# A change to a kernel

A Trainium2 kernel in raw Bass. Each change is traced through the code before it is run; then its result is given, and at the end why.

## The inputs

From the reference program:

~~~python
kernel_name = 'mk_vit_tower_postln_d1_tok_img1024_r4_8a078d'
~~~

The reference program's inputs, by name, type and shape:

~~~text
x: float32 [16, 3, 96, 96]
L0_tok_W: float32 [768, 256]
L0_attn_ln1_g: float32 [256]
L0_attn_ln1_b: float32 [256]
L0_attn_Wqkv: float32 [256, 768]
L0_attn_bqkv: float32 [768]
L0_attn_Wo: float32 [256, 256]
L0_attn_bo: float32 [256]
L0_attn_ln2_g: float32 [256]
L0_attn_ln2_b: float32 [256]
L0_attn_W1: float32 [256, 1024]
L0_attn_b1: float32 [1024]
L0_attn_W2: float32 [1024, 256]
L0_attn_b2: float32 [256]
L0_ffn_W1: float32 [8, 256, 1024]
L0_ffn_b1: float32 [8, 1024]
L0_ffn_W2: float32 [8, 1024, 256]
L0_ffn_b2: float32 [8, 256]
L0_ffn_Wr: float32 [256, 8]
L0_ffn_br: float32 [8]
~~~

## The kernel

This version passes the check below. Parts that the changes do not touch are left out, as marked.

~~~python
from contextlib import ExitStack
import numpy as np
import concourse.bass as bass
from concourse.bass import ds
from concourse import mybir
ALU = mybir.AluOpType
ACT = mybir.ActivationFunctionType
F32 = mybir.dt.float32
BF16 = mybir.dt.bfloat16
I32 = mybir.dt.int32
AX = mybir.AxisListType.X
P = 128
IMGS, SEQ, D, H, HD = 16, 36, 256, 16, 16
TOK = IMGS * SEQ
KT = D // P
TILES = [(t, min(P, TOK - t)) for t in range(0, TOK, P)]
NT = len(TILES)
PATCH_K = 3 * 16 * 16 // P
F = 1024
FT = F // P
E = 8
PAIRS = IMGS // 2
EARLY_IMGS = 2 * P // SEQ // 2 * 2
HG = 3
GROUPS = [(o, min(HG, H - o)) for o in range(0, H, HG)]
VW = HD + 1
HB = 3 * HG
OT_AT = 2 * HB * VW
HO = 2 * HB
CH = P
NCH = (TOK - E) // CH + E
EXP_W = KT * F + FT * D
ROW_W = D + 2
EPS = 1e-5
NEG = -1e30
def const_layout():
    at, out = 0, {}
    for name, w in (("ident", P), ("headmask", 4), ("cos", NT * HD), ("sin", NT * HD), ("before", P), ("ones", P),
                    ("vmask", H * VW), ("causal", 8 * SEQ), ("id64", 64), ("tokno", NT), ("thr", E * NT),
                    ("earlier", E * E), ("chunkno", (NCH + 1) * E), ("slotno", CH), ("eidx", E)):
        out[name] = (at, at + w)
        at += w
    return out, at
def shape_constants():
# ... lines 45 to 47 left out
    def put(name, a):
        lo, hi = lay[name]
        c[:, lo:hi] = np.broadcast_to(a, (P,) + a.shape[1:]).reshape(P, hi - lo)
# ... lines 51 to 64 left out
    put("causal", np.tile(ca, (1, 8)))
    put("id64", (q[:, None] == np.arange(64)[None, :]).astype(np.float32))
    put("tokno", p[:, None] + P * np.arange(NT)[None, :] + 1.0)
    put("thr", np.tile(CH * np.arange(NT), E)[None, :])
# ... lines 69 to 73 left out
def tower(nc, xT_d, tokw_d, wqkv_d, wo_d, w1_d, w2_d, we_d, wr_d, b1_d, rows_d, cols_d, eb_d, const_d, out_d):
    ctx = ExitStack()
    with ctx:
        def sb(name, shape, dt=F32):
            return ctx.enter_context(nc.sbuf_tensor(name, shape, dt))
        def sem(name):
            return ctx.enter_context(nc.semaphore(name))
        lay, cw = const_layout()
        const = sb("const", [P, cw])
        def cst(name):
            return const[:, lay[name][0]:lay[name][1]]
        ident = cst("ident")
        xs_dram = nc.dram_tensor("chunk_rows", [(NCH + 1) * CH, ROW_W], F32, kind="Internal").ap()
        eb_dram = nc.dram_tensor("expert_bias_parts", [3, E * D], BF16, kind="Internal").ap()
        v_dram = nc.dram_tensor("v_scratch", [TOK, D], F32, kind="Internal").ap()
        RES = 2
# ... lines 90 to 92 left out
        def carve(n):
            at[0] += n
            assert at[0] <= (E - RES) * EXP_W
            return early[:, at[0] - n:at[0]]
# ... lines 97 to 115 left out
        res = sb("res", [P, NT, D])
        mid = sb("mid", [P, NT, D])
        pay = sb("pay", [P, NT, ROW_W])
        x2 = carve(NT * D).rearrange("p (i c) -> p i c", i=NT)
# ... lines 120 to 122 left out
        mv = sb("mv", [P, NT, 2])
        nw = sb("nw", [P, 4, NT])
# ... lines 125 to 130 left out
        QTW = TOK + 32
# ... lines 132 to 148 left out
        EBP = E * D // P
# ... lines 150 to 170 left out
        score = [ctx.enter_context(nc.psum_tensor(f"bank{b}{b + 1}", [P, 1024], F32)) for b in (0, 2)]
        bank = [score[b // 2][:, (b % 2) * 512:(b % 2 + 1) * 512] for b in range(4)]
        bank45 = ctx.enter_context(nc.psum_tensor("bank45", [P, 1024], F32))
        bank += [bank45[:, 0:512], bank45[:, 512:1024]]
        bank67 = ctx.enter_context(nc.psum_tensor("bank67", [P, 1024], F32))
# ... lines 176 to 187 left out
        pl = sem("pl")
# ... lines 189 to 211 left out
        oT_mm = sem("oT_mm")
        oT_ready = sem("oT_ready")
        mid_ready = sem("mid_ready")
        wo_mm = sem("wo_mm")
        x2_ready = sem("x2_ready")
        hx_ready = sem("hx_ready")
        up_mm = sem("up_mm")
# ... lines 219 to 225 left out
        eb_rest = sem("eb_rest")
        ebp_out = sem("ebp_out")
        ebr_in = sem("ebr_in")
        zero_ready = sem("zero_ready")
        rows_cleared = sem("rows_cleared")
        bf_ready = sem("bf_ready")
        logit_mm = sem("logit_mm")
        shift_ready = sem("shift_ready")
        expl_ready = sem("expl_ready")
        onehot_ready = sem("onehot_ready")
        rank_mm = sem("rank_mm")
        stat_ready = sem("stat_ready")
        row_ready = sem("row_ready")
        pay_ready = sem("pay_ready")
        meta_ready = sem("meta_ready")
        xs_out = sem("xs_out")
        x0_in = sem("x0_in")
        xe_in = sem("xe_in")
        xeT_mm = sem("xeT_mm")
        xeT_ready = sem("xeT_ready")
        perm_ready = sem("perm_ready")
        b1s_ready = sem("b1s_ready")
        w1s_ready, eup_mm, gh_ready, eh_ready = ([sem(f"{name}{s}") for s in range(2)] for name in
                                                 ("w1s_ready", "eup_mm", "gh_ready", "eh_ready"))
        ey_mm = sem("ey_mm")
        xk_ready = sem("xk_ready")
        y_room = sem("y_room")
        eout_ready = sem("eout_ready")
        store_begun = sem("store_begun")
        eout_room = sem("eout_room")
        estep = [sem(f"estep{j}") for j in range(14)]
        block = ctx.enter_context(nc.Block())
        def inverse_root(eng, link, vh, y, a, b, var):
            link(eng.tensor_scalar(vh, var, EPS, -0.5, ALU.add, ALU.mult))
            link(eng.tensor_scalar(y.bitcast(I32), vh.bitcast(I32), -0.5, float(0x5F3759DF - 0x40400000),
                                   ALU.mult, ALU.add))
            for _ in range(3):
                if y.shape[1] == 1:
                    link(eng.scalar_tensor_tensor(out=b, in0=y, scalar=y, in1=vh, op0=ALU.mult, op1=ALU.mult))
                else:
                    link(eng.tensor_tensor(a, y, y, ALU.mult))
                    link(eng.tensor_tensor(b, a, vh, ALU.mult))
                link(eng.scalar_tensor_tensor(out=y, in0=b, scalar=1.5, in1=y, op0=ALU.add, op1=ALU.mult))
        def chunks_in_use(eng):
            eng.wait_ge(meta_ready, 2)
            return eng.value_load(metai[0:1, NCH + 1:NCH + 2], min_val=1, max_val=NCH)
        @block.sync
        def _(sp):
            for k in range(PATCH_K):
                sp.dma_start(xT[:, k, :], xT_d[:, k, :]).then_inc(xt_in[k], 16)
                sp.dma_start(tokw[:, k, :], tokw_d[:, k, :]).then_inc(xt_in[k], 16)
            sp.dma_start(const[:, :], const_d).then_inc(const_in, 16)
            sp.dma_start(cols[:, :], cols_d).then_inc(const_in, 16)
            sp.dma_start(rows[:, :], rows_d.broadcast_to((P, 5 * D + E))).then_inc(rows_in, 16)
            sp.dma_start(wqkv[:, :, :], wqkv_d).then_inc(wqkv_in, 16)
# ... lines 281 to 290 left out
            for i, (t0, n) in enumerate(TILES):
                sp.wait_ge(vt_ready, i + 1)
                sp.dma_start(v_dram[t0:t0 + n, :], vt[0:n, i, :]).then_inc(vt_out[i], 16)
                if i in (2, NT - 1):
                    part = 0 if i == 2 else 1
                    lo, hi = (0, EARLY_IMGS) if part == 0 else (EARLY_IMGS, IMGS)
                    for t in range(2) if part == 0 else range(2, NT):
                        sp.wait_ge(vt_out[t], 16)
                    for j in range(HG):
                        sp.dma_start(vrep[SEQ * j:SEQ * (j + 1), lo:hi, :],
                                     v_dram.rearrange("(i k) c -> k i c", k=SEQ)[:, lo:hi, :])\
                            .then_inc(vrep_in[part], 16)
            for e in range(RES):
                sp.dma_start(we[:, e * EXP_W:(e + 1) * EXP_W], we_d[e]).then_inc(we_in[e], 16)
            sp.wait_ge(eb_split, 3)
            sp.dma_start(eb_dram.rearrange("s (p c) -> p s c", p=P), ebp[:, :, :]).then_inc(ebp_out, 16)
            sp.wait_ge(av_mm, PAIRS)
            sp.wait_ge(ebp_out, 16)
            for e in range(RES, E - 1):
                sp.dma_start(we[:, e * EXP_W:(e + 1) * EXP_W], we_d[e]).then_inc(we_in[e], 16)
            sp.wait_ge(oT_ready, PAIRS)
            sp.dma_start(ebr, eb_dram).then_inc(ebr_in, 16)
            sp.wait_ge(up_mm, 2 * FT)
# ... lines 314 to 326 left out
        def _(pe):
            def transpose_tile(l, i):
                t0, n = TILES[i]
                b = bank[(1 if l == 2 else 5) + i % 2]
                pe.wait_ge(nrm_ready[l], i + 1)
                if i >= 2:
                    pe.wait_ge(nT_ready[l], i - 1)
                for k in range(KT):
                    last = pe.transpose(b[:, k * P:k * P + n], nrm[l][0:n, i, k * P:(k + 1) * P], ident[0:n, 0:n])
                last.then_inc(nT_mm[l], 1)
            def embed(i, k):
                t0, n = TILES[i]
                last = pe.matmul(bank[i][0:n, 0:D], xT[:, k, t0:t0 + n], tokw[:, k, :],
                                 start=(k == 0), stop=(k == PATCH_K - 1))
                if k == PATCH_K - 1:
                    last.then_inc(tok_mm, 1)
# ... lines 343 to 368 left out
            def project_v(i):
                t0, n = TILES[i]
                dst = bank[6 if i == NT - 1 else 2 * (i % 2) + 1]
                for k in range(KT):
                    last = pe.matmul(dst[0:n, 0:D], nT[:, k, t0:t0 + n], wqkv[:, k, 2 * D:3 * D],
                                     start=(k == 0), stop=(k == KT - 1))
                last.then_inc(v_mm, 1)
            def turn_qk(i):
                t0, n = TILES[i]
                pe.wait_ge(rope_ready, i + 1)
                if i == 0:
                    pe.wait_ge(res_ready, NT)
                else:
                    pe.wait_ge(qT_ready, i)
                    pe.wait_ge(km_ready, i)
                for j, dst in enumerate((bank[4][:, 0:P], bank[4][:, P:2 * P], bank[7][:, 0:P], bank[4][:, 2 * P:3 * P])):
                    last = pe.transpose(dst[:, 0:n], ropec[0:n, i % 2, j * P:(j + 1) * P], ident[0:n, 0:n])
                last.then_inc(qkT_mm, 1)
            transpose_tile(0, 1)
            for i in range(NT):
                project_qk(i)
                if i < NT - 1:
                    project_v(i)
                if i + 2 < NT:
                    transpose_tile(0, i + 2)
                if i >= 1:
                    turn_qk(i - 1)
            def scores(p):
                tiles = -(-min((2 * p + 1) * SEQ + 64, TOK) // P)
                pe.wait_ge(qT_ready, tiles)
                pe.wait_ge(km_ready, tiles)
                if p == 0:
                    pe.wait_ge(mask_ready, 2)
                    pe.wait_ge(qk_ready, NT)
                    pe.wait_ge(vt_ready, NT - 1)
                if p == PAIRS - 1:
                    pe.wait_ge(qpad_ready, 1)
                if p >= 2:
                    pe.wait_ge(dif_ready, p - 1)
                for half in range(2):
                    r = slice(64 * half, 64 * half + 64)
                    for im in range(2):
                        pe.matmul(bank[2 * (p % 2) + half][64 * im:64 * im + 64, 0:8 * SEQ], id64[r, :], caus[r, :],
                                  start=True, stop=False, skip_group_check=True)
                for t in range(KT):
                    for half in range(2):
                        r = slice(64 * half, 64 * half + 64)
                        for im in range(2):
                            q0 = (2 * p + im) * SEQ
                            last = pe.matmul(bank[2 * (p % 2) + half][64 * im:64 * im + 64,
                                                                      t * 4 * SEQ:(t + 1) * 4 * SEQ],
                                             qT[r, t, q0:q0 + 64], km[r, t, :, q0:q0 + SEQ],
                                             start=False, stop=True, skip_group_check=True)
                last.then_inc(score_mm, 1)
            def turn_probs(p):
                pe.wait_ge(prob_ready, p + 1)
                if p >= 1:
                    pe.wait_ge(pT_ready, p)
                else:
                    pe.wait_ge(nT_ready[0], NT)
                    pe.wait_ge(qT_ready, NT)
                    pe.wait_ge(km_ready, NT)
                for g, (o, nh) in enumerate(GROUPS):
                    last = pe.transpose(bank45[0:nh * SEQ, g * P:(g + 1) * P],
                                        prob[:, p % 2, o * SEQ:(o + nh) * SEQ], ident)
                last.then_inc(pT_mm, 1)
            def values(p):
                pe.wait_ge(pT_ready, p + 1)
                pe.wait_ge(vb_ready, p + 2)
                if p == 0:
                    pe.wait_ge(vt_ready, NT)
                if 1 <= p < PAIRS - 1:
                    pe.wait_ge(on_ready, p)
                    pe.wait_ge(oT_ready, p)
                for g, (o, nh) in enumerate(GROUPS):
                    dst = bank[(4 if p == PAIRS - 1 else 6) + g // 3][:, 0:2 * HB * VW].rearrange("p (i n) -> p i n", i=2)
                    last = pe.matmul(dst[:, :, (g % 3) * HG * VW:(g % 3 + 1) * HG * VW], pT[0:nh * SEQ, p % 2, g, :],
                                     vb[0:nh * SEQ, 2 * p:2 * p + 2, o:o + HG, :].rearrange("p i o c -> p i (o c)"),
                                     start=True, stop=True)
                last.then_inc(av_mm, 1)
            def turn_out(p):
                pe.wait_ge(on_ready, p + 1)
                if p == PAIRS - 1:
                    pe.wait_ge(oT_ready, p)
                for k in range(KT):
                    last = pe.transpose(bank[6 + k][:, OT_AT:OT_AT + P], on[:, p % 2, k * P:(k + 1) * P], ident)
                last.then_inc(oT_mm, 1)
            def out_proj(i):
                t0, n = TILES[i]
                if i == 0:
                    pe.wait_ge(mlp_in, 64)
                    pe.wait_ge(dif_ready, PAIRS)
                if i == 3:
                    pe.wait_ge(pT_ready, PAIRS)
                pe.wait_ge(oT_ready, -(-(t0 + n) // (2 * SEQ)))
                for k in range(KT):
                    last = pe.matmul(bank[i][0:n, 0:D], oT[:, k, t0:t0 + n], wo[:, k, :],
                                     start=(k == 0), stop=(k == KT - 1))
                last.then_inc(wo_mm, 1)
            project_v(NT - 1)
            scores(0)
            scores(1)
            turn_qk(NT - 1)
            scores(2)
            turn_probs(0)
            for p in range(2, PAIRS):
                if p >= 3:
                    scores(p)
                    turn_out(p - 3)
                turn_probs(p - 1)
                values(p - 2)
            out_proj(0)
            out_proj(1)
            turn_out(PAIRS - 3)
            turn_probs(PAIRS - 1)
            values(PAIRS - 2)
            values(PAIRS - 1)
            out_proj(2)
            turn_out(PAIRS - 2)
            turn_out(PAIRS - 1)
            out_proj(3)
            for i in range(3):
                transpose_tile(1, i)
            out_proj(4)
            HT = TOK // 2
            half_tiles = [-(-HT * (s + 1) // P) for s in range(2)]
            for s in range(2):
                pe.wait_ge(nT_ready[1], half_tiles[s])
                for j in range(FT):
                    q = s * FT + j
                    if q == 0:
                        pe.wait_ge(x2_ready, NT)
                    if q == FT - 3:
                        for i in range(half_tiles[0], NT):
                            transpose_tile(1, i)
                    if q >= 4:
                        pe.wait_ge(hid_ready, q - 3)
                    for k in range(KT):
                        last = pe.matmul(bank[q % 4][:, 0:HT], w1[:, k, j * P:(j + 1) * P],
                                         nT[:, k, s * HT:(s + 1) * HT], start=(k == 0), stop=(k == KT - 1))
                    last.then_inc(up_mm, 1)
            for i, (t0, n) in enumerate(TILES):
                pe.wait_ge(hid_ready, FT if t0 + n <= HT else 2 * FT)
                if i == 1:
                    pe.wait_ge(nT_ready[1], NT)
                for j in range(FT):
                    last = pe.matmul(bank[(4 + i) % 8][0:n, 0:D], hidT[:, j, t0:t0 + n], w2[:, j, :],
                                     start=(j == 0), stop=(j == FT - 1))
                last.then_inc(down_mm, 1)
            def logits(i):
                t0, n = TILES[i]
                if i == 0:
                    pe.wait_ge(rows_in, 16)
                pe.matmul(bank[3][0:n, i * E:(i + 1) * E], cst("ones")[0:1, 0:n], rows[0:1, 5 * D:],
                          start=True, stop=False)
                pe.wait_ge(nT_ready[2], i + 1)
                for k in range(KT):
                    last = pe.matmul(bank[3][0:n, i * E:(i + 1) * E], nT[:, k, t0:t0 + n], wr[:, k, :],
                                     start=False, stop=(k == KT - 1))
                return last
            transpose_tile(2, 0)
# ... lines 530 to 536 left out
            for i in range(NT + 1):
                for j in range(min(i + 1, NT)):
                    last = pe.matmul(bank[4][:, i * E:(i + 1) * E], beforeb[:, :] if j == i else onesb[:, :],
                                     onehotb[:, j, :], start=(j == 0), stop=(j == min(i, NT - 1)))
            last.then_inc(rank_mm, 1)
            def turn_rows(c):
                pe.wait_ge(xe_in, 16 * c)
                for k in range(KT):
                    last = pe.transpose(bank[5][:, k * P:(k + 1) * P], xe[:, k * P:(k + 1) * P], ident)
                last.then_inc(xeT_mm, 1)
            def expert_up(c, first=False):
                pe.wait_ge(xeT_ready, c + 1)
                for s in range(2):
                    pe.wait_ge(w1s_ready[s], c + 1)
                    if not first:
                        pe.wait_ge(gh_ready[s], c)
                    for j in range(4):
                        for k in range(KT):
                            at = (2 * s + k) * 512 + j * P
                            last = pe.matmul(bank[s][:, j * P:(j + 1) * P], w1s[:, at // D, at % D:at % D + P],
                                             xeT[:, k, :], start=(k == 0), stop=(k == KT - 1))
                    last.then_inc(eup_mm[s], 1)
            def expert_down(done, e, dst=bank[6], last_chunk=False):
                hidden, ready = (gh, gh_ready) if last_chunk else (eh, eh_ready)
                pe.wait_ge(ready[0], done)
                if not last_chunk:
                    pe.wait_ge(y_room, done)
                pe.matmul(dst[:, 0:D], onesb[0:3, :], ebr[:, ds(e * D, D)], start=True, stop=False)
                for j in range(FT):
                    if j == 4:
                        pe.wait_ge(ready[1], done)
                    last = pe.matmul(dst[:, 0:D], hidden[:, j, :], we[:, ds(e * EXP_W + KT * F + j * D, D)],
                                     start=False, stop=(j == FT - 1))
                last.then_inc(ey_mm, 1)
            pe.wait_ge(perm_ready, 1)
# ... lines 572 to 578 left out
            def expert_of(c):
                return pe.value_load(metai[0:1, ds(c, 1)], min_val=0, max_val=E - 1)
            pe.wait_ge(ebr_in, 16)
            for e in range(E):
                pe.wait_ge(we_in[e], 16)
            expert_up(0, first=True)
            turn_rows(1)
            expert_up(1)
            turn_rows(2)
            expert_down(1, expert_of(0))
            with pe.Fori(2, NCH) as c:
                with pe.If(c < n_chunks):
                    expert_up(c)
                    turn_rows(c + 1)
                    expert_down(c, expert_of(c - 1))
            expert_down(n_chunks, expert_of(n_chunks - 1), bank[7], last_chunk=True)
        @block.vector
        def _(v):
            count = [0]
            def link(ins):
                count[0] += 1
                ins.then_inc(dve, 1)
                v.wait_ge(dve, count[0])
            def stats(src, i):
                n = TILES[i][1]
                link(v.bn_stats(bst[0:n, i, :], src[0:n, i, :]))
                v.bn_aggr(mv[0:n, i, :], bst[0:n, i, :]).then_inc(stat_ready, 1)
            seen = [0]
            def normalise(l, src, lo, hi):
                seen[0] += hi - lo
                v.wait_ge(stat_ready, seen[0])
                vh, y, a, b = (nw[:, j, lo:hi] for j in range(4))
                inverse_root(v, link, vh, y, a, b, mv[:, lo:hi, 1])
                for i in range(lo, hi):
                    n = TILES[i][1]
                    v.tensor_scalar(nrm[l][0:n, i, 0:D], src[0:n, i, :], mv[0:n, i, 0:1], nw[0:n, 1, i:i + 1],
                                    ALU.subtract, ALU.mult).then_inc(nrm_ready[l], 1)
            def empty_qk(i):
                n = TILES[i][1]
                v.wait_ge(qk_mm, i + 1)
                if i == 0:
                    v.wait_ge(rows_in, 16)
                if i >= 2:
                    v.wait_ge(ropec_ready, i - 1)
                v.tensor_tensor(qk[0:n, i % 2, :], bank[2 * (i % 2)][0:n, :], rows[0:n, 0:2 * D],
                                ALU.add).then_inc(qk_ready, 1)
            def empty_v(i):
                n = TILES[i][1]
                src = bank[6 if i == NT - 1 else 2 * (i % 2) + 1]
                v.wait_ge(v_mm, i + 1)
                v.tensor_tensor(vt[0:n, i, :], src[0:n, 0:D], rows[0:n, 2 * D:3 * D],
                                ALU.add).then_inc(vt_ready, 1)
            def rotate(i):
                n = TILES[i][1]
                v.wait_ge(qk_ready, i + 1)
                if i >= 2:
                    v.wait_ge(rope_ready, i - 1)
                q4 = qk[0:n, i % 2, :].rearrange("p (h a c) -> p h a c", a=2, c=HD // 2)
                s4 = ropes[0:n, i % 2, :].rearrange("p (h a c) -> p h a c", a=2, c=HD // 2)
                sn = cst("sin")[0:n, i * HD:(i + 1) * HD].rearrange("p (o a c) -> p o a c", o=1, a=2)
                for a in range(2):
                    last = v.tensor_tensor(s4[:, :, a, :], q4[:, :, 1 - a, :],
                                           sn[:, :, a, :].broadcast_to((n, 2 * H, HD // 2)), ALU.mult)
                last.then_inc(ropes_ready, 1)
            def mask_keys(i):
                t0, n = TILES[i]
                v.wait_ge(qkT_mm, i + 1)
                src = bank[7][:, 0:n].rearrange("p (o n) -> p o n", o=1).broadcast_to((P, 4, n))
                hm = cst("headmask").rearrange("p (h o) -> p h o", o=1).broadcast_to((P, 4, n))
                v.tensor_tensor(km[:, 0, :, t0:t0 + n], src, hm, ALU.mult).then_inc(km_ready, 1)
            link(v.memset(mv[:, :, :], 1.0))
            link(v.memset(onehotb[:, :, :], 0.0))
            for lo, hi in ((0, 1), (1, 3), (3, NT)):
                for i in range(lo, hi):
                    v.wait_ge(res_ready, i + 1)
                    stats(res, i)
                normalise(0, res, lo, hi)
            v.wait_ge(const_in, 32)
            for i in range(NT):
                empty_qk(i)
                if i < NT - 1:
                    empty_v(i)
                rotate(i)
                if i >= 1:
                    mask_keys(i - 1)
            empty_v(NT - 1)
            def soft_in(p):
                v.wait_ge(score_mm, p + 1)
                if p >= 2:
                    v.wait_ge(prob_ready, p - 1)
                s4 = score[p % 2][:, :].rearrange("p (b n) -> p b n", b=2)[:, :, 0:8 * SEQ]\
                    .rearrange("p b (h k) -> p b h k", k=SEQ)
                link(v.tensor_reduce(mx[:, p % 2, :].rearrange("p (b h) -> p b h", b=2), s4, AX, ALU.max))
                v.tensor_tensor(dif[:, p % 2, :].rearrange("p (b h k) -> p b h k", b=2, k=SEQ), s4,
                                mx[:, p % 2, :].rearrange("p (b h o) -> p b h o", b=2, o=1)
                                .broadcast_to((P, 2, 8, SEQ)), ALU.subtract).then_inc(dif_ready, 1)
            def soft_out(p):
                v.wait_ge(av_mm, p + 1)
                if p >= 2:
                    v.wait_ge(oT_mm, p - 1)
                o4 = (bank45 if p == PAIRS - 1 else bank67)[:, :].rearrange("p (b n) -> p b n", b=2)[:, :, 0:2 * HB * VW]\
                    .rearrange("p b (i o c) -> p b i o c", i=2, c=VW)
                for im in range(2):
                    r = slice(64 * im, 64 * im + 64)
                    last = v.reciprocal(rinv[r, p % 2, :].rearrange("p (b h) -> p b h", b=2), o4[r, :, im, :, HD])
                link(last)
                for im in range(2):
                    r = slice(64 * im, 64 * im + 64)
                    last = v.tensor_tensor(
                        on[r, p % 2, :].rearrange("p (b o c) -> p b o c", b=2, c=HD), o4[r, :, im, :, 0:HD],
                        rinv[r, p % 2, :].rearrange("p (b h o) -> p b h o", b=2, o=1)
                        .broadcast_to((64, 2, HB, HD)), ALU.mult)
                last.then_inc(on_ready, 1)
            def add_x2(i):
                n = TILES[i][1]
                v.wait_ge(wo_mm, i + 1)
                v.wait_ge(mid_ready, i + 1)
                v.tensor_tensor(x2[0:n, i, :], bank[i][0:n, 0:D], mid[0:n, i, :], ALU.add).then_inc(x2_ready, 1)
                v.wait_ge(x2_ready, i + 1)
                stats(x2, i)
            soft_in(0)
            mask_keys(NT - 1)
            for p in range(1, PAIRS + 2):
                if p < PAIRS:
                    soft_in(p)
                if p == PAIRS:
                    add_x2(0)
                    add_x2(1)
                if p >= 2:
                    soft_out(p - 2)
            add_x2(2)
            normalise(1, x2, 0, 3)
            for i in range(3, NT):
                add_x2(i)
            normalise(1, x2, 3, NT)
            v.wait_ge(rows_cleared, 16)
            for lo, hi in ((0, NT - 2), (NT - 2, NT - 1), (NT - 1, NT)):
                for i in range(lo, hi):
                    n = TILES[i][1]
                    v.wait_ge(down_mm, i + 1)
                    v.wait_ge(hx_ready, i + 1)
                    link(v.tensor_tensor(mid[0:n, i, :], bank[(4 + i) % 8][0:n, 0:D], res[0:n, i, :], ALU.add))
                    stats(mid, i)
                normalise(2, mid, lo, hi)
            lgb = [P, NT, E]
            v.tensor_copy(pay[:, :, D + 1], cst("tokno")).then_inc(pay_ready, 1)
            v.wait_ge(logit_mm, 1)
            full = NT - 1
            last_n = TILES[full][1]
            lgp = bank[3][:, 0:NT * E].rearrange("p (i e) -> p i e", e=E)
            link(v.tensor_reduce(lmax[:, :], lgp, AX, ALU.max))
            top = lmax[:, :].rearrange("p (i o) -> p i o", o=1).broadcast_to(lgb)
            link(v.tensor_tensor(first[:, :, :], lgp, top, ALU.is_equal))
            v.tensor_tensor(lg[:, :, :], lgp, top, ALU.subtract).then_inc(shift_ready, 1)
            eidx = cst("eidx").rearrange("p (o e) -> p o e", o=1).broadcast_to(lgb)
            link(v.scalar_tensor_tensor(out=first[:, :, :], in0=first[:, :, :], scalar=-float(E), in1=eidx,
                                        op0=ALU.mult, op1=ALU.add))
            link(v.tensor_reduce(row[:, :], first[:, :, :], AX, ALU.min))
            chosen = row[:, :].rearrange("p (i o) -> p i o", o=1).broadcast_to(lgb)
# ... lines 738 to 741 left out
            v.wait_ge(expl_ready, 1)
            link(v.tensor_reduce(gate[:, :], lg[:, :, :], AX, ALU.add))
            v.reciprocal(pay[:, :, D], gate[:, :]).then_inc(pay_ready, 1)
            v.wait_ge(rank_mm, 1)
# ... lines 746 to 748 left out
            link(v.tensor_tensor(t5, counts.broadcast_to((P, E, NT)), cst("thr").rearrange("p (e j) -> p e j", e=E),
                                 ALU.is_gt))
            link(v.tensor_reduce(cnt[:, 1, :], t5, AX, ALU.add))
            t8 = tmp[:, 0:E * E].rearrange("p (a b) -> p a b", a=E)
            link(v.tensor_tensor(t8, cnt[:, 1, :].rearrange("p (o e) -> p o e", o=1).broadcast_to((P, E, E)),
                                 cst("earlier").rearrange("p (a b) -> p a b", a=E), ALU.mult))
            link(v.tensor_reduce(cnt[:, 3, :], t8, AX, ALU.add))
            link(v.scalar_tensor_tensor(out=first[:, :, :],
                                        in0=cnt[:, 3, :].rearrange("p (o e) -> p o e", o=1).broadcast_to(lgb),
                                        scalar=float(CH), in1=ranks, op0=ALU.mult, op1=ALU.add))
            link(v.tensor_tensor(first[:, :, :], first[:, :, :], onehot[:, :, :], ALU.mult))
            link(v.tensor_reduce(row[:, :], first[:, :, :], AX, ALU.add))
            v.tensor_copy(rowi[:, :], row[:, :]).then_inc(row_ready, 1)
# ... lines 762 to 769 left out
            link(v.tensor_reduce(meta[:, :], tc, AX, ALU.add))
            v.tensor_scalar(metai[:, 0:NCH + 1], meta[:, :], float(E - 1), None, ALU.min).then_inc(meta_ready, 1)
            v.tensor_copy(metai[:, NCH + 1:NCH + 2], cnt[:, 2, E - 1:E]).then_inc(meta_ready, 1)
            n_chunks = chunks_in_use(v)
            def keep_rows(c):
                v.wait_ge(xeT_mm, c + 1)
                v.tensor_copy(xeT[:, :, :].rearrange("p k n -> p (k n)"), bank[5][:, 0:2 * P]).then_inc(xeT_ready, 1)
                v.tensor_copy(xk[:, ds(((c + 1) % 4) * ROW_W, ROW_W)], xe).then_inc(xk_ready, 1)
            def keep_hidden(done, before=None):
                for s in range(2):
                    v.wait_ge(gh_ready[s], done)
                    if before is not None and s == 0:
                        v.wait_ge(ey_mm, before)
                    v.tensor_copy(eh[:, 4 * s:4 * s + 4, :], gh[:, 4 * s:4 * s + 4, :]).then_inc(eh_ready[s], 1)
            def step(j, done, ins):
                ins.then_inc(estep[j], 1)
                v.wait_ge(estep[j], done)
            def finish(done, b=0):
                kept = (done % 4) * ROW_W
                at_step = [0]
                z, st = ez[b], est[:, b, :]
                def link_step(ins):
                    step(at_step[0], done, ins)
                    at_step[0] += 1
# ... lines 794 to 796 left out
                v.scalar_tensor_tensor(out=z, in0=bank[6 + b][:, 0:D], scalar=xk[:, ds(kept + D, 1)],
                                       in1=xk[:, ds(kept, D)], op0=ALU.mult, op1=ALU.add).then_inc(y_room, 1)
                v.wait_ge(y_room, done + 1)
                link_step(v.bn_stats(st[:, 0:6], z))
# ... lines 801 to 803 left out
                v.scalar_tensor_tensor(out=eti[:, b:b + 1], in0=xk[:, ds(kept + D + 1, 1)], scalar=-1.0,
                                       in1=st[:, 12:13], op0=ALU.add, op1=ALU.add).then_inc(eout_ready, 1)
                v.tensor_scalar(eout[b], z, st[:, 6:7], st[:, 9:10], ALU.subtract, ALU.mult).then_inc(eout_ready, 1)
            v.sem_inc(y_room, 1)
            v.sem_inc(eout_room, 1)
# ... lines 809 to 825 left out
        def _(a):
            def keep_tokens(i):
                n = TILES[i][1]
                a.wait_ge(tok_mm, i + 1)
                a.activation(res[0:n, i, :], bank[i][0:n, 0:D], ACT.Copy).then_inc(res_ready, 1)
            def affine_T(l, i, g, b):
                t0, n = TILES[i]
                a.wait_ge(nT_mm[l], i + 1)
                for k in range(KT):
                    last = a.activation(nT[:, k, t0:t0 + n], bank[5 + i % 2][:, k * P:k * P + n], ACT.Identity,
                                        scale=cols[:, g * KT + k:g * KT + k + 1],
                                        bias=cols[:, b * KT + k:b * KT + k + 1])
                last.then_inc(nT_ready[l], 1)
            def copy_qT(i):
                t0, n = TILES[i]
                a.wait_ge(qkT_mm, i + 1)
                for h in range(4):
                    a.activation(km[:, 1, h, t0:t0 + n], bank[4][:, 2 * P:2 * P + n], ACT.Copy,
                                 scale=cst("headmask")[:, h:h + 1])
                a.activation(qT[:, :, t0:t0 + n], bank[4][:, 0:2 * P].rearrange("p (t n) -> p t n", t=KT)[:, :, 0:n],
                             ACT.Copy).then_inc(qT_ready, 1)
            for i in range(NT - 1):
                keep_tokens(i)
            a.wait_ge(const_in, 32)
            affine_T(0, 0, 0, 1)
            keep_tokens(NT - 1)
            affine_T(0, 1, 0, 1)
            for i in range(NT):
                if i + 2 < NT:
                    affine_T(0, i + 2, 0, 1)
                if i >= 1:
                    copy_qT(i - 1)
            copy_qT(NT - 1)
            def exps(p):
                a.wait_ge(dif_ready, p + 1)
                if p >= 2:
                    a.wait_ge(pT_mm, p - 1)
                a.activation(prob[:, p % 2, :], dif[:, p % 2, :], ACT.Exp, scale=float(HD) ** -0.5)\
                    .then_inc(prob_ready, 1)
            def copy_pT(p):
                a.wait_ge(pT_mm, p + 1)
                if p >= 2:
                    a.wait_ge(av_mm, p - 1)
                full = len(GROUPS) - 1
                a.activation(pT[0:HG * SEQ, p % 2, 0:full, :].rearrange("p g n -> p (g n)"),
                             bank45[0:HG * SEQ, 0:full * P], ACT.Copy)
                nh = GROUPS[full][1]
                a.activation(pT[0:nh * SEQ, p % 2, full, :], bank45[0:nh * SEQ, full * P:(full + 1) * P],
                             ACT.Copy).then_inc(pT_ready, 1)
            def copy_oT(p):
                a.wait_ge(oT_mm, p + 1)
                src = bank67[:, :].rearrange("p (t n) -> p t n", t=KT)[:, :, OT_AT:OT_AT + P]\
                    .rearrange("p t (i q) -> p t i q", i=2)[:, :, :, 0:SEQ]
                dst = oT[:, :, 2 * p * SEQ:(2 * p + 2) * SEQ].rearrange("p t (i q) -> p t i q", i=2)
                a.activation(dst, src, ACT.Copy).then_inc(oT_ready, 1)
            for p in range(PAIRS + 3):
                if p >= 3:
                    copy_oT(p - 3)
                if 2 <= p <= PAIRS:
                    copy_pT(p - 1)
                if p < PAIRS:
                    exps(p)
                if p == 1:
                    copy_pT(0)
            HT = TOK // 2
# ... lines 891 to 910 left out
            def stage(s, e):
                a.activation(w1s[:, 4 * s:4 * s + 4, :].rearrange("p k n -> p (k n)"),
                             we[:, ds(e * EXP_W + s * KT * 512, KT * 512)], ACT.Copy).then_inc(w1s_ready[s], 1)
            def stage_bias(e):
                a.activation(b1s[:, :], b1[:, ds(e * FT, FT)], ACT.Copy).then_inc(b1s_ready, 1)
# ... lines 916 to 929 left out
            def expert_of(c):
                return a.value_load(metai[0:1, ds(c, 1)], min_val=0, max_val=E - 1)
# ... lines 932 to 936 left out
            stage_bias(expert_of(0))
            gelu(0, True)
            with a.Fori(1, NCH) as c:
                with a.If(c < n_chunks):
                    gelu(c, False)
        @block.gpsimd
        def _(g):
            g.memset(zero, 0.0).then_inc(zero_ready, 1)
            g.wait_ge(const_in, 32)
            g.tensor_copy(beforeb[:, :], cst("before")).then_inc(bf_ready, 1)
            g.tensor_copy(onesb[:, :], cst("ones")).then_inc(bf_ready, 1)
            g.tensor_copy(caus[:, :], cst("causal")).then_inc(mask_ready, 1)
            g.tensor_copy(id64[:, :], cst("id64")).then_inc(mask_ready, 1)
            g.memset(qT[:, :, TOK:QTW], 0.0).then_inc(qpad_ready, 1)
            for i, (t0, n) in enumerate(TILES):
                g.wait_ge(qk_ready, i + 1)
                if i >= 2:
                    g.wait_ge(qkT_mm, i - 1)
                cs = cst("cos")[0:n, i * HD:(i + 1) * HD].rearrange("p (o c) -> p o c", o=1).broadcast_to((n, 2 * H, HD))
                g.tensor_tensor(ropec[0:n, i % 2, :].rearrange("p (h c) -> p h c", c=HD),
                                qk[0:n, i % 2, :].rearrange("p (h c) -> p h c", c=HD), cs, ALU.mult)\
                    .then_inc(ropec_ready, 1)
                g.wait_ge(ropec_ready, i + 1)
                g.wait_ge(ropes_ready, i + 1)
                g.tensor_tensor(ropec[0:n, i % 2, :], ropec[0:n, i % 2, :], ropes[0:n, i % 2, :],
                                ALU.add).then_inc(rope_ready, 1)
            R = HG * SEQ
            vm = cst("vmask")[0:R, :].rearrange("p (i o c) -> p i o c", i=1, c=VW)
            g.tensor_copy(vb[0:R, :, 0:H, HD], vm[:, :, :, HD].broadcast_to((R, IMGS, H)))
            g.memset(vb[0:R, :, H:HO, 0:HD], 0.0)
            g.memset(vb[0:R, :, H:HO, HD], 1.0).then_inc(vb_ready, 1)
            for p in range(PAIRS):
                if p == 0:
                    g.wait_ge(vrep_in[0], 16 * HG)
                if 2 * p == EARLY_IMGS:
                    g.wait_ge(vrep_in[1], 16 * HG)
                src = vrep[0:R, 2 * p:2 * p + 2, :].rearrange("p i (o c) -> p i o c", c=HD)
                g.tensor_tensor(vb[0:R, 2 * p:2 * p + 2, 0:H, 0:HD], src, vm[:, :, :, 0:HD].broadcast_to((R, 2, H, HD)), ALU.mult)\
                    .then_inc(vb_ready, 1)
            g.wait_ge(eb_in, 16)
            for s in range(3):
                g.tensor_copy(ebp[:, s, :], ebf[:, s, :]).then_inc(eb_split, 1)
                g.wait_ge(eb_split, s + 1)
                if s < 2:
                    g.tensor_tensor(ebf[:, s + 1, :], ebf[:, s, :], ebp[:, s, :], ALU.subtract).then_inc(eb_rest, 1)
                    g.wait_ge(eb_rest, s + 1)
            for i, (t0, n) in enumerate(TILES):
                g.wait_ge(res_ready, i + 1)
                g.tensor_tensor(mid[0:n, i, :], res[0:n, i, :], rows[0:n, 3 * D:4 * D], ALU.add).then_inc(mid_ready, 1)
            for i, (t0, n) in enumerate(TILES):
                g.wait_ge(x2_ready, i + 1)
                g.tensor_tensor(res[0:n, i, :], res[0:n, i, :], x2[0:n, i, :], ALU.add).then_inc(pl, 1)
                g.wait_ge(pl, i + 1)
                g.tensor_tensor(res[0:n, i, :], res[0:n, i, :], rows[0:n, 4 * D:5 * D], ALU.add).then_inc(hx_ready, 1)
            g.wait_ge(row_ready, 1)
            g.wait_ge(pay_ready, 2)
            g.wait_ge(rows_cleared, 16)
            for i, (t0, n) in enumerate(TILES):
                g.indirect_dma_start(xs_dram, bass.IndirectOffsetOnAxis(rowi[0:n, i:i + 1], 0), pay[0:n, i, :], None)\
                    .then_inc(xs_out, 16)
            n_chunks = chunks_in_use(g)
            def store(done, b=0):
                g.wait_ge(eout_ready, 2 * done)
                g.sem_inc(store_begun, 1)
                g.indirect_dma_start(out_d, bass.IndirectOffsetOnAxis(eti[:, b:b + 1], 0), eout[b], None,
                                     bounds_check=TOK - 1, oob_is_err=False).then_inc(out_st, 16)
                if b == 0:
                    g.wait_ge(out_st, 16 * done)
                    g.sem_inc(eout_room, 1)
            store(1)
            with g.Fori(2, NCH + 1) as c:
# ... lines 1008 to 1013 left out
def kernel(x, L0_tok_W, L0_attn_ln1_g, L0_attn_ln1_b, L0_attn_Wqkv, L0_attn_bqkv, L0_attn_Wo, L0_attn_bo,
# ... lines 1015 to 1018 left out
    def on_partitions(w):
        w = np.asarray(w)
        return w.reshape(-1, P, w.shape[-1]).transpose(1, 0, 2)
    heads = [t * 8 + half * 4 + h4 for half in range(2) for t in range(2) for h4 in range(4)]
    slot_cols = np.concatenate([np.arange(h * HD, (h + 1) * HD) for h in heads])
# ... lines 1024 to 1042 left out
    args = [nc.dram_tensor(k + "_in", a.shape, F32, kind="ExternalInput").ap() for k, a in arrays.items()]
    out = nc.dram_tensor("out", (TOK, D), F32, kind="ExternalOutput").ap()
# ... lines 1045 to 1048 left out
~~~

## The check

Each version is built for the chip and then run in the instruction-level simulator with its race detector on. The run must end, and the outputs must be finite and agree with the reference within bounds. A version can fail by a data race, a semaphore race, a deadlock, NaN or inf, wrong values, a read of memory that it has not written, or a refusal by the build. The simulator fills memory that was never written with NaN and refuses most reads of bytes that still belong to an earlier tile.

## Change 1, to the kernel above

~~~diff
--- before.py
+++ after.py
@@ -235,6 +235,7 @@
         onehot_ready = sem("onehot_ready")
         rank_mm = sem("rank_mm")
         stat_ready = sem("stat_ready")
+        root_ready = sem("root_ready")
         row_ready = sem("row_ready")
         pay_ready = sem("pay_ready")
         meta_ready = sem("meta_ready")
@@ -255,17 +256,21 @@
         eout_room = sem("eout_room")
         estep = [sem(f"estep{j}") for j in range(14)]
         block = ctx.enter_context(nc.Block())
-        def inverse_root(eng, link, vh, y, a, b, var):
+        def inverse_root(eng, link, vh, y, a, b, var, fused=True):
             link(eng.tensor_scalar(vh, var, EPS, -0.5, ALU.add, ALU.mult))
             link(eng.tensor_scalar(y.bitcast(I32), vh.bitcast(I32), -0.5, float(0x5F3759DF - 0x40400000),
                                    ALU.mult, ALU.add))
             for _ in range(3):
-                if y.shape[1] == 1:
+                if fused and y.shape[1] == 1:
                     link(eng.scalar_tensor_tensor(out=b, in0=y, scalar=y, in1=vh, op0=ALU.mult, op1=ALU.mult))
                 else:
                     link(eng.tensor_tensor(a, y, y, ALU.mult))
                     link(eng.tensor_tensor(b, a, vh, ALU.mult))
-                link(eng.scalar_tensor_tensor(out=y, in0=b, scalar=1.5, in1=y, op0=ALU.add, op1=ALU.mult))
+                if fused:
+                    link(eng.scalar_tensor_tensor(out=y, in0=b, scalar=1.5, in1=y, op0=ALU.add, op1=ALU.mult))
+                else:
+                    link(eng.tensor_scalar(b, b, 1.5, None, ALU.add))
+                    link(eng.tensor_tensor(y, b, y, ALU.mult))
         def chunks_in_use(eng):
             eng.wait_ge(meta_ready, 2)
             return eng.value_load(metai[0:1, NCH + 1:NCH + 2], min_val=1, max_val=NCH)
@@ -391,8 +396,8 @@
                     project_v(i)
                 if i + 2 < NT:
                     transpose_tile(0, i + 2)
-                if i >= 1:
-                    turn_qk(i - 1)
+                if i >= 2:
+                    turn_qk(i - 2)
             def scores(p):
                 tiles = -(-min((2 * p + 1) * SEQ + 64, TOK) // P)
                 pe.wait_ge(qT_ready, tiles)
@@ -466,6 +471,7 @@
                                      start=(k == 0), stop=(k == KT - 1))
                 last.then_inc(wo_mm, 1)
             project_v(NT - 1)
+            turn_qk(NT - 2)
             scores(0)
             scores(1)
             turn_qk(NT - 1)
@@ -486,18 +492,20 @@
             out_proj(2)
             turn_out(PAIRS - 2)
             turn_out(PAIRS - 1)
+            transpose_tile(1, 0)
             out_proj(3)
-            for i in range(3):
-                transpose_tile(1, i)
+            pe.wait_ge(oT_ready, PAIRS)
+            transpose_tile(1, 1)
             out_proj(4)
+            transpose_tile(1, 2)
             HT = TOK // 2
             half_tiles = [-(-HT * (s + 1) // P) for s in range(2)]
             for s in range(2):
                 pe.wait_ge(nT_ready[1], half_tiles[s])
                 for j in range(FT):
                     q = s * FT + j
-                    if q == 0:
-                        pe.wait_ge(x2_ready, NT)
+                    if q < 4:
+                        pe.wait_ge(x2_ready, q + 1)
                     if q == FT - 3:
                         for i in range(half_tiles[0], NT):
                             transpose_tile(1, i)
@@ -509,6 +517,8 @@
                     last.then_inc(up_mm, 1)
             for i, (t0, n) in enumerate(TILES):
                 pe.wait_ge(hid_ready, FT if t0 + n <= HT else 2 * FT)
+                if i == 0:
+                    pe.wait_ge(x2_ready, NT)
                 if i == 1:
                     pe.wait_ge(nT_ready[1], NT)
                 for j in range(FT):
@@ -599,16 +609,19 @@
                 count[0] += 1
                 ins.then_inc(dve, 1)
                 v.wait_ge(dve, count[0])
+            seen = [0]
             def stats(src, i):
                 n = TILES[i][1]
+                seen[0] += 1
                 link(v.bn_stats(bst[0:n, i, :], src[0:n, i, :]))
                 v.bn_aggr(mv[0:n, i, :], bst[0:n, i, :]).then_inc(stat_ready, 1)
-            seen = [0]
-            def normalise(l, src, lo, hi):
-                seen[0] += hi - lo
-                v.wait_ge(stat_ready, seen[0])
-                vh, y, a, b = (nw[:, j, lo:hi] for j in range(4))
-                inverse_root(v, link, vh, y, a, b, mv[:, lo:hi, 1])
+            def normalise(l, src, lo, hi, by_pool=0):
+                if by_pool:
+                    v.wait_ge(root_ready, by_pool)
+                else:
+                    v.wait_ge(stat_ready, seen[0])
+                    vh, y, a, b = (nw[:, j, lo:hi] for j in range(4))
+                    inverse_root(v, link, vh, y, a, b, mv[:, lo:hi, 1])
                 for i in range(lo, hi):
                     n = TILES[i][1]
                     v.tensor_scalar(nrm[l][0:n, i, 0:D], src[0:n, i, :], mv[0:n, i, 0:1], nw[0:n, 1, i:i + 1],
@@ -652,16 +665,22 @@
                 for i in range(lo, hi):
                     v.wait_ge(res_ready, i + 1)
                     stats(res, i)
-                normalise(0, res, lo, hi)
+                if lo < 3:
+                    normalise(0, res, lo, hi)
             v.wait_ge(const_in, 32)
             for i in range(NT):
                 empty_qk(i)
+                if i == 0:
+                    rotate(i)
+                    normalise(0, res, 3, NT, by_pool=1)
                 if i < NT - 1:
                     empty_v(i)
-                rotate(i)
-                if i >= 1:
-                    mask_keys(i - 1)
+                if i > 0:
+                    rotate(i)
+                if i >= 2:
+                    mask_keys(i - 2)
             empty_v(NT - 1)
+            mask_keys(NT - 2)
             def soft_in(p):
                 v.wait_ge(score_mm, p + 1)
                 if p >= 2:
@@ -706,8 +725,9 @@
                     add_x2(1)
                 if p >= 2:
                     soft_out(p - 2)
+            normalise(1, x2, 0, 2, by_pool=2)
             add_x2(2)
-            normalise(1, x2, 0, 3)
+            normalise(1, x2, 2, 3)
             for i in range(3, NT):
                 add_x2(i)
             normalise(1, x2, 3, NT)
@@ -719,7 +739,10 @@
                     v.wait_ge(hx_ready, i + 1)
                     link(v.tensor_tensor(mid[0:n, i, :], bank[(4 + i) % 8][0:n, 0:D], res[0:n, i, :], ALU.add))
                     stats(mid, i)
-                normalise(2, mid, lo, hi)
+                if lo == NT - 1:
+                    normalise(2, mid, NT - 2, NT - 1, by_pool=3)
+                if lo != NT - 2:
+                    normalise(2, mid, lo, hi)
             lgb = [P, NT, E]
             v.tensor_copy(pay[:, :, D + 1], cst("tokno")).then_inc(pay_ready, 1)
             v.wait_ge(logit_mm, 1)
@@ -853,8 +876,9 @@
             for i in range(NT):
                 if i + 2 < NT:
                     affine_T(0, i + 2, 0, 1)
-                if i >= 1:
-                    copy_qT(i - 1)
+                if i >= 2:
+                    copy_qT(i - 2)
+            copy_qT(NT - 2)
             copy_qT(NT - 1)
             def exps(p):
                 a.wait_ge(dif_ready, p + 1)
@@ -948,6 +972,17 @@
             g.tensor_copy(caus[:, :], cst("causal")).then_inc(mask_ready, 1)
             g.tensor_copy(id64[:, :], cst("id64")).then_inc(mask_ready, 1)
             g.memset(qT[:, :, TOK:QTW], 0.0).then_inc(qpad_ready, 1)
+            count = [0]
+            def link(ins):
+                count[0] += 1
+                ins.then_inc(pl, 1)
+                g.wait_ge(pl, count[0])
+            def roots(lo, hi, stats):
+                g.wait_ge(stat_ready, stats)
+                vh, y, a, b = (nw[:, j, lo:hi] for j in range(4))
+                inverse_root(g, link, vh, y, a, b, mv[:, lo:hi, 1], fused=False)
+                g.sem_inc(root_ready, 1)
+            roots(3, NT, NT)
             for i, (t0, n) in enumerate(TILES):
                 g.wait_ge(qk_ready, i + 1)
                 if i >= 2:
@@ -983,11 +1018,12 @@
             for i, (t0, n) in enumerate(TILES):
                 g.wait_ge(res_ready, i + 1)
                 g.tensor_tensor(mid[0:n, i, :], res[0:n, i, :], rows[0:n, 3 * D:4 * D], ALU.add).then_inc(mid_ready, 1)
+            roots(0, 2, NT + 2)
             for i, (t0, n) in enumerate(TILES):
                 g.wait_ge(x2_ready, i + 1)
-                g.tensor_tensor(res[0:n, i, :], res[0:n, i, :], x2[0:n, i, :], ALU.add).then_inc(pl, 1)
-                g.wait_ge(pl, i + 1)
+                link(g.tensor_tensor(res[0:n, i, :], res[0:n, i, :], x2[0:n, i, :], ALU.add))
                 g.tensor_tensor(res[0:n, i, :], res[0:n, i, :], rows[0:n, 4 * D:5 * D], ALU.add).then_inc(hx_ready, 1)
+            roots(NT - 2, NT - 1, 3 * NT - 1)
             g.wait_ge(row_ready, 1)
             g.wait_ge(pay_ready, 2)
             g.wait_ge(rows_cleared, 16)
~~~

### Trace

1. The diff in order.
- A new semaphore `root_ready`. `inverse_root` gains `fused`; with False it uses only `tensor_scalar` and `tensor_tensor`.
- PE: `turn_qk` runs two tiles late instead of one (banks 4, 7). `transpose_tile(1, 0..2)` (banks 5, 6, 5) are interleaved with `out_proj(3)` and `out_proj(4)` (banks 3, 4), with a wait on `oT_ready`. The single `x2_ready` wait at q == 0 becomes q + 1 for q < 4, plus NT at down tile 0.
- Vector: `seen` counts in `stats`. `normalise` may take its roots from Pool through `root_ready` 1, 2, 3. `rotate(0)` moves before `empty_v(0)`, and the normalising of tiles 3, 4 moves later, behind `empty_qk(0)` and `rotate(0)`. `mask_keys` is one tile later. `normalise(1, ...)` splits into 0..1, 2 and 3..4, and layer 2 tile 3 goes through Pool.
- ACT: `copy_qT` is one tile later.
- Pool: `link` on `pl`, and three `roots` calls that read `mv` and write `nw`.

2. Constants: TOK = 576, NT = 5 (tiles of 128 ×4, then 64), KT = 2, PAIRS = 8, FT = 8.

3. Are the `stat_ready` targets right? Layer 0 gives 5. `add_x2(0)` and `add_x2(1)` give 7 = NT + 2. Layer 1 ends at 10. Layer 2 tile 3 makes 14 = 3 * NT - 1. Vector's own targets are 1, 3, 8 (tile 2), 10, 13 and 15, because `seen[0] += 1` runs in `stats`. All agree.

4. Are the Pool operations legal? Operands are SBUF only (`nw`, `mv`), as the Trainium skill's PSUM page demands of GpSimd. `fused=False` leaves `scalar_tensor_tensor` out. Two-column slices stay two-dimensional. The int32 bitcast step is the same arithmetic as on Vector, and three Newton steps follow: y² · vh, plus 1.5, times y. `a` is written before `b` reads it. Every operation passes through `link`, so Pool waits on `pl` before the next; the GPSIMD page's warning on consecutive Pool instructions is met by these waits.

5. Does `pl` stay consistent? The hx loop now uses `link` too, so the count runs on from the roots. `g.sem_inc(root_ready, 1)` follows the wait for the last linked operation, so it cannot announce an unfinished write.

6. Do `mv` and `nw` race between Vector and Pool?
- Call 1 writes `nw` columns 3, 4 while Vector used only 0..2. The idle partitions of tile 4 in `mv` hold 1.0 from the linked memset.
- Call 2 writes columns 0, 1. Their layer 0 readers fed `nrm_ready[0]`, then PE, and at length `wo_mm`, which precedes the sixth and seventh stats.
- Call 3 writes column 3. Its layer 1 reader fed `nrm_ready[1]`, nT, the up and down matmuls, and then `down_mm`, before stat 14. Meanwhile Vector may run `bn_aggr` on `mv[.., 4, :]`, which is another column.
- Vector reads `nw` and the means only after `root_ready`, which follows `stat_ready` on Pool. No pair is left unordered.

7. Does the layer 0 start deadlock? Vector collects five stats before any by-pool wait. Pool reaches `roots(3, NT, NT)` after waits on `const_in` only. Vector then does `empty_qk(0)`, which needs `project_qk(0)` and so `nT_ready[0]`, tile 0. `rotate(0)` needs its own `qk_ready`. The normalising of 3, 4 needs `root_ready` 1. PE's `transpose_tile(0, 3)` in trip 1 needs `nrm_ready[0]` 4, which comes without `empty_v(0)`. No cycle.

8. The later `turn_qk`, by trips.
- Trip 2: PE runs `turn_qk(0)` after `transpose_tile(0, 4)`, with `rope_ready` 1 and `res_ready` 5. Vector reaches `mask_keys(0)` after `rotate(2)`, which needs only `rope_ready` 1. Pool's product 2 waits for `qkT_mm` 1, which is not behind it.
- Trip 3: `turn_qk(1)` needs `rope_ready` 2, `qT_ready` 1, `km_ready` 1. `rotate(3)` needs `rope_ready` 2. All come earlier.
- Trip 4: `empty_qk(4)` needs `ropec_ready` 3, which needs `qkT_mm` 1. `turn_qk(2)` then lets `mask_keys(2)` go.
- After: `turn_qk(3)` needs `km_ready` 3 and `qT_ready` 3, both available. `mask_keys(3)` precedes `soft_in(0)`. `turn_qk(4)` wants 4 of each. `scores(0)` and `scores(1)` need one and two tiles. The chain runs out.
- Banks 4 and 7 are still guarded by the `qT_ready` and `km_ready` waits in `turn_qk`; bank 4's embed data by `res_ready` NT.

9. Are banks 1 and 3 still free when `project_v(2)` and `project_v(3)` write them? `project_v` prints no wait. Formerly `turn_qk(0)` came before `project_v(2)` and waited on `rope_ready`, which depends on `rotate(0)`, then issued after `empty_v(0)`. Both of those orders are gone. The direct guard would be a `vt_ready` or later `qk_ready` wait in `project_qk`, whose lines are left out. No printed line decides this, so it stays open as the main doubt.

10. The layer 1 tail on PE. `transpose_tile(1, 0)` writes bank 5, last held by `values(7)` and read by `soft_out(7)`. `turn_out(7)` waited on `on_ready` 8, which closes it. `transpose_tile(1, 1)` writes bank 6, read by `copy_oT(7)`; `pe.wait_ge(oT_ready, PAIRS)` closes it. `out_proj(4)` writes bank 4, also read by `soft_out(7)`, closed by the same `on_ready` 8. `transpose_tile(1, 2)` reuses bank 5 behind `nT_ready[1]` 1.

11. Can that tail lock? `nrm_ready[1]` 1 and 2 need `root_ready` 2, so stat 7, so `out_proj(0)` and `out_proj(1)`, issued long before. Pool's mid loop, which `add_x2` needs, precedes `roots(0, 2, ...)`. `add_x2(2)` needs `out_proj(2)`, also earlier. Tile 3 needs `out_proj(3)`, after the transpose of tile 0. Tile 4 needs only `nrm_ready[1]` 2 before it. It flows.

12. The split `x2_ready` wait: up matmul q writes bank q for q = 0..3, where `add_x2(q)` read; x2_ready ≥ q + 1 fits exactly. Bank 4 is next written by down tile 0, after `x2_ready` NT. Bank 5 waits for `nT_ready[1]` NT as before.

13. Layer 2: lo = 0 normalises 0..2; lo = 3 only gathers stats; lo = 4 does tile 3 by Pool (`root_ready` 3), then tile 4. Ready order stays 0..4. All down matmuls are issued before `transpose_tile(2, 0)`, and Pool's hx loop ends before `roots(3, 4)`, so `down_mm` 5 and `hx_ready` 5 arrive.

14. Weighing: every printed producer and consumer keeps an ordering, and no wait cycle was found. The riskiest new access that can be closed is Pool's overwrite of `nw` columns, closed by `g.wait_ge(stat_ready, stats)` and `v.wait_ge(root_ready, by_pool)`. The remaining doubt is banks 1 and 3 under `project_v`, which depends on lines left out; if those lacked a wait, the failure would be a data race. The forecast is that the version passes.

Verdict before the run: it passes the check (chance of passing: 75 in 100).

### Result

The version passed the check.

## Why change 1 passed

A near version failed with a data race:

~~~text
RaceCondition: Single-core race (core 0)
READ(pay) without proper synchronization with prior op WRITE(pay) which is DVE instruction #187, but this READ is only synchronized with DVE instructions through #186.
Prior Instruction I-1501 : DVE TensorScalarPtr wait:S[root_ready]>=3 out=[dt.float32@pay_set+774:[[1290, 128], [1, 256]]] in=[dt.float32@mid_set+768:[[1280, 128], [1, 256]], dt.float32@mv_set+6:[[10, 128], [1, 1]], dt.float32@nw_set+8:[[20, 128], [1, 1]]] op0=AluOpType.subtract reverse0=False op1=AluOpType.mult reverse1=False apply_transpose=False is_tensor_scalar_addr=False is_scalar_tensor_tensor=False is_tensor_tensor_scan=False negate_second_output=False  update:S[nrm_ready2]++1
[cut]
~~~

From that version to this one:

~~~diff
--- before.py
+++ after.py
@@ -740,7 +740,8 @@
                     link(v.tensor_tensor(mid[0:n, i, :], bank[(4 + i) % 8][0:n, 0:D], res[0:n, i, :], ALU.add))
                     stats(mid, i)
+                if lo == NT - 1:
+                    normalise(2, mid, NT - 2, NT - 1, by_pool=3)
                 if lo != NT - 2:
                     normalise(2, mid, lo, hi)
-            normalise(2, mid, NT - 2, NT - 1, by_pool=3)
             lgb = [P, NT, E]
             v.tensor_copy(pay[:, :, D + 1], cst("tokno")).then_inc(pay_ready, 1)
~~~

The easiest place to break is the last tile pair of the final normalisation. `transpose_tile` waits on a count, `pe.wait_ge(nrm_ready[l], i + 1)`, so it takes the increments to arrive in tile order. Here `if lo == NT - 1:` runs `normalise(2, mid, NT - 2, NT - 1, by_pool=3)` before `normalise(2, mid, lo, hi)`, so tile 3 gives increment 4 and tile 4 gives increment 5.

The near version called it after the loop, so tile 4 gave increment 4 and tile 3 came last. Its message fits: the unsynchronised write is at `pay_set+774`, that is 3 × 258, with inputs `mid_set+768`, `mv_set+6` and `nw_set+8`, all tile 3, after `wait:S[root_ready]>=3` and updating `nrm_ready2`. That write is #187 and the READ is ordered only through #186, likely tile 4's write. The reader is cut off in the message; it is likely the PE transpose of tile 3, whose wait for 4 tile 4 had already met.

The deciding rule comes from the code (a counting wait names no tile) and the message. That Vector runs its queue in FIFO order is from the Trainium skill's PSUM page.

On a chip. No chip run of this version is shown, and a pass in the simulator leaves that open.

The trace in hindsight. The forecast was right. Step 13 decided it, in "Ready order stays 0..4", though without naming the `nrm_ready` wait in `transpose_tile` that depends on it; step 14 ranked the `nw` overwrite as the riskiest access instead.

Step 8, "which needs only rope_ready 1", is false: `rotate(2)` also waits for `qk_ready` 3. Step 11, "Tile 4 needs only nrm_ready[1] 2 before it", is false: `pe.wait_ge(oT_ready, PAIRS)`, a wait for 8, also stands before `out_proj(4)`. Neither makes a cycle.

Step 9 left banks 1 and 3 under `project_v` to left-out lines; the pass settles that doubt for the simulator only. Step 7 also leaned on the left-out `project_qk`.

To carry over. When some tiles' work is deferred to wait for another engine, check that a semaphore counted per tile is still incremented in tile order, because a wait for i + 1 does not say which tile arrived.
